# A change to a kernel

A Trainium2 kernel in Tile. Each change is traced through the code before it is run; then its result is given, and at the end why.

## The inputs

From the reference program:

~~~python
kernel_name = 'mk_xattn_ffn_d2_seqx_r4_4a0068'
~~~

The reference program's inputs, by name, type and shape:

~~~text
x: float32 [16, 256, 256]
ctx_1024: float32 [16, 256, 256]
mask_Bx1xSxS2_ik1: int32 [16, 1, 256, 256]
L0_xattn_W_out: float32 [256, 256]
L0_xattn_b_out: float32 [256]
L0_ffn_w1: float32 [1024, 256]
L0_ffn_b1: float32 [1024]
L0_ffn_w2: float32 [256, 1024]
L0_ffn_b2: float32 [256]
L1_xattn_Wq: float32 [256, 256]
L1_xattn_bq: float32 [256]
L1_xattn_Wk: float32 [256, 256]
L1_xattn_bk: float32 [256]
L1_xattn_Wv: float32 [256, 256]
L1_xattn_bv: float32 [256]
L1_xattn_Wo: float32 [256, 256]
L1_xattn_bo: float32 [256]
L1_ffn_Wfc_s: float32 [256, 1024]
L1_ffn_bfc_s: float32 [1024]
L1_ffn_Wproj_s: float32 [1024, 256]
L1_ffn_bproj_s: float32 [256]
L1_ffn_Wr: float32 [256, 8]
L1_ffn_Wfc: float32 [8, 256, 1024]
L1_ffn_bfc: float32 [8, 1024]
L1_ffn_Wproj: float32 [8, 1024, 256]
L1_ffn_bproj: float32 [8, 256]
~~~

## The kernel

This version passes the check below. Parts that the changes do not touch are left out, as marked.

~~~python
from contextlib import ExitStack
import concourse.bass as bass
import concourse.tile as tile
from concourse import bass_isa, mybir
from concourse._compat import with_exitstack
from concourse.masks import make_identity
F32 = mybir.dt.float32
BF16 = mybir.dt.bfloat16
I32 = mybir.dt.int32
U32 = mybir.dt.uint32
AF = mybir.ActivationFunctionType
ALU = mybir.AluOpType
# ... lines 13 to 15 left out
P = 128
# ... lines 17 to 21 left out
def tile_kernel(ctx: ExitStack, tc: tile.TileContext, io: dict, out: bass.AP):
    nc = tc.nc
    x_d, ctx_d, mask_d = io["x"], io["ctx_1024"], io["mask_Bx1xSxS2_ik1"]
    B, S, D = x_d.shape
    H, HD = 16, 16
    DC = D // P
    QT = S // P
    NT = B * QT
    F = io["L0_ffn_w1"].shape[0]
    FC = F // P
    NE = io["L1_ffn_Wr"].shape[1]
# ... lines 33 to 38 left out
    const = ctx.enter_context(tc.tile_pool(name="const", bufs=1))
    small = ctx.enter_context(tc.tile_pool(name="small", bufs=4))
    until_moe = ctx.enter_context(ExitStack())
    early = until_moe.enter_context(tc.tile_pool(name="early", bufs=1, side="right"))
    kx = until_moe.enter_context(tc.tile_pool(name="kx", bufs=3, side="right"))
# ... lines 44 to 52 left out
    ident = const.tile([P, P], F32, name="ident")
    make_identity(nc, ident)
# ... lines 55 to 57 left out
    nc.scalar.copy(ident16, ident)
# ... lines 59 to 68 left out
    woutT = early.tile([P, DC, D], F32, name="woutT")
# ... lines 70 to 72 left out
    def ln_stats(mv, t):
        st = small.tile([P, 6], F32, tag="bn", name=f"bn_{t}")
        nc.vector.bn_stats(st, x[:, t, :])
        nc.vector.bn_aggr(mv[:, t, :], st)
    def ln_rstd(rstd, mv, t0, n, who, by=1.0):
        ve = small.tile([P, n], F32, tag="ve", name=f"ve_{who}_{t0}")
        nc.vector.tensor_scalar(ve, mv[:, t0 : t0 + n, 1], LN_EPS, None, ALU.add)
        first = small.tile([P, n], I32, tag="r0", name=f"r0_{who}_{t0}")
        nc.vector.tensor_scalar(first, ve.bitcast(I32), -0.5, float(0x5F3759DF), ALU.mult, ALU.add)
        y = first.bitcast(F32)
        for i in range(3):
            last = i == 2
            k = by if last else 1.0
            u = small.tile([P, n], F32, tag="r1", name=f"r1_{who}_{t0}_{i}")
            nc.vector.tensor_mul(u, y, y)
            nc.vector.scalar_tensor_tensor(u, u, -0.5 * k, ve, ALU.mult, ALU.mult)
            z = rstd[:, t0 : t0 + n] if last else y
            nc.vector.scalar_tensor_tensor(z, u, 1.5 * k, y, ALU.add, ALU.mult)
    def ln_apply(dst, mv, rstd, t):
        nc.vector.tensor_scalar(
            dst, x[:, t, :], mv[:, t, 0:1], rstd[:, t : t + 1], ALU.subtract, ALU.mult
        )
    def new_stats(who):
        mv = const.tile([P, NT, 2], F32, tag="mv_" + who, name="mv_" + who)
        rstd = const.tile([P, NT], F32, tag="rstd_" + who, name="rstd_" + who)
        return mv, rstd
    mv0, rstd0 = new_stats("0")
    mv1, rstd1 = new_stats("1")
    mv2, rstd2 = new_stats("2")
    mv3, rstd3 = new_stats("3")
    rmax1 = early.tile([P, NT], F32, name="rmax1")
    wkq = early.tile([P, DC, D], F32, name="wkq")
    wvo = early.tile([P, DC, D], F32, name="wvo")
    bkq = early.tile([P, DC], F32, name="bkq")
    kbq = early.tile([P, DC], F32, name="kbq")
    bvo3 = early.tile([P, D], BF16, name="bvo3")
    csum = early.tile([P, DC, B], F32, name="csum")
    with tc.tile_pool(name="pa", bufs=2) as pa, tc.tile_pool(
        name="ps_w", bufs=3, space=PSUM
# ... lines 112 to 121 stand in the diff
        def prep_wout():
            wraw = pa.tile([P, DC, D], F32, tag="wout", bufs=1, name="wout_raw")
# ... lines 124 to 130 stand in the diff
                yield
        integers = {}
        def quant_weight(w_d, s, who):
            n_out, n_in = w_d.shape
            oc_n = n_out // P
            step = max(512 // n_in, 1)
            w = pa.tile([P, oc_n, n_in], F32, tag="wraw", bufs=1, name="w_" + who)
            nc.gpsimd.dma_start(w, w_d.rearrange("(c p) d -> p c d", p=P))
            yield
            for c in range(0, oc_n, step):
                nc.vector.tensor_reduce(
                    s[:, c : c + step],
                    w[:, c : c + step, :],
                    axis=AX.X,
                    op=ALU.max,
                    apply_absolute_value=True,
                )
                yield
            nc.vector.tensor_scalar(s, s, Q_EPS, 1.0 / 127.0, ALU.max, ALU.mult)
            r = small.tile([P, oc_n], F32, tag="wr" + who, bufs=1, name="r_" + who)
            nc.vector.reciprocal(r, s)
            for c in range(0, oc_n, step):
                for i in range(c, c + step):
                    nc.vector.tensor_scalar(
                        w[:, i, :], w[:, i, :], r[:, i : i + 1], MAGIC, ALU.mult, ALU.add
                    )
                yield
                part = w[:, c : c + step, :]
                nc.vector.tensor_scalar(part, part, MAGIC, -128.0, ALU.subtract, ALU.max)
                yield
            while who == "w2" and "w1_turned" not in integers:
                yield
            q = pa.tile([P, oc_n, n_in], BF16, tag="wq", bufs=1, name="q_" + who)
            for c in range(0, oc_n, step):
                nc.vector.tensor_scalar(
                    q[:, c : c + step, :], w[:, c : c + step, :], 127.0, None, ALU.min
                )
                if c + step < oc_n:
                    yield
            integers[who] = q
            yield
        def turn_weight(wT, who):
            while who not in integers:
                yield
            q = integers[who]
            oc_n, ic_n = q.shape[1], q.shape[2] // P
# ... lines 177 to 183 stand in the diff
                        )
                    nc.scalar.copy(wT[:, i0 : i0 + n, oc * P : (oc + 1) * P], tp)
                    if oc + 1 == oc_n and i0 + n == ic_n:
                        integers[who + "_turned"] = True
                    yield
# ... lines 189 to 214 stand in the diff
                        pw[:, c : c + 1],
                        aT[:, ec, c * P : (c + 1) * P],
                        bcol[:, at + ec : at + ec + 1],
                        start=(ec == 0),
                        stop=(ec == DC - 1),
                    )
            nc.scalar.copy(dst, pw)
            yield
        def pair_weights():
            wT = [
                pa.tile([P, DC, D], F32, tag="turned", bufs=2, name=f"turned{i}") for i in range(2)
            ]
            yield from turned(wq, wT[0], "wqT")
            yield from turned(wk, wT[1], "wkT")
            yield from product(wkq, wT[1], wT[0])
            yield from by_vector(bkq, wT[0], C_BK)
            yield from by_vector(kbq, wT[1], C_BQ)
            wvT = pa.tile([P, DC, D], F32, tag="turned", bufs=2, name="turned2")
            bvb = pa.tile([P, DC, P], F32, tag="dg", bufs=1, name="bvb")
            nc.vector.tensor_copy(
                bvb, bcol[:, C_BV : C_BV + DC].unsqueeze(2).to_broadcast([P, DC, P])
# ... lines 236 to 242 stand in the diff
                )
            left = pa.tile([P, D], F32, tag="bvo", bufs=1, name="bvo")
            nc.vector.tensor_tensor(left, pw, bo_row, ALU.add)
            nc.vector.memset(bvo3, 0.0)
            for i in range(3):
                part = pa.tile([P, D], BF16, tag="bvo_part", bufs=1, name=f"bvo_part{i}")
                nc.vector.tensor_copy(part, left)
                nc.vector.tensor_copy(bvo3[32 * i : 32 * i + 1, :], part[32 * i : 32 * i + 1, :])
                if i < 2:
                    nc.vector.tensor_tensor(left, left, part, ALU.subtract)
            yield
        def background():
            yield from prep_wout()
            yield from columns()
            yield from pair_weights()
            yield from turn_weight(w1T, "w1")
            yield from turn_weight(w2T, "w2")
        def integer_weights():
            yield from quant_weight(io["L0_ffn_w1"], sw1, "w1")
            yield from quant_weight(io["L0_ffn_w2"], sw2, "w2")
        def stats0(b0, b1):
            t0, t1 = b0 * QT, b1 * QT
            for t in range(t0, t1):
                ln_stats(mv0, t)
            ln_rstd(rstd0, mv0, t0, t1 - t0, "0", scale)
        def stats_ahead():
            yield
            yield
            for b0, b1 in [(3, 4)] + [(b, b + 2) for b in range(4, B, 2)]:
                for b in range(b0, b1):
                    for t in range(b * QT, (b + 1) * QT):
                        ln_stats(mv0, t)
                    yield
                ln_rstd(rstd0, mv0, b0 * QT, (b1 - b0) * QT, "0", scale)
                yield
                for _ in range(0 if b0 == 3 else 5):
                    yield
        G = H // 4
        HP = 32
        cxps = [pa.tile([P, QT, H, HP], F32, tag=f"cxp{i}", bufs=1, name=f"cxp{i}") for i in range(4)]
        qps = [pa.tile([P, QT, H, HP], F32, tag=f"qp{i}", bufs=1, name=f"qp{i}") for i in range(2)]
        def clear_context(t_, eng):
            eng.memset(t_, 0.0)
            for g in range(G):
                eng.memset(t_[:, :, 4 * g : 4 * g + 4, HD + g : HD + g + 1], 1.0)
            eng.memset(t_[:, :, :, HD + G : HD + G + 1], 1.0)
# ... lines 289 to 308 stand in the diff
                    nc.gpsimd.dma_start(
                        xs_d[j * ST : (j + 1) * ST, :].rearrange("(t p) d -> p t d", p=P), zero
                    )
        seqs, fetched = {}, {}
        order = {}
        def behind():
            return tc.issue_after(order["last"])
        def fetch(b):
            cx = pa.tile([P, QT, D], F32, tag="cx", bufs=2, name=f"cx{b}")
            nc.sync.dma_start(cx, ctx_d[b].rearrange("(t p) d -> p t d", p=P))
            mi = pa.tile([P, QT, S], I32, tag="mi", name=f"mi{b}")
            nc.sync.dma_start(mi, mask_d[b, 0].rearrange("(t p) k -> p t k", p=P))
            fetched[b] = cx, mi
        def prep(b):
            if b not in fetched:
# ... lines 324 to 329 stand in the diff
                clear_context(cxp, nc.gpsimd)
            spread = nc.gpsimd.tensor_copy(
                cxp[:, :, :, :HD], cx.rearrange("p t (h d) -> p t h d", d=HD)
            ).ins
            if b >= 2:
                clear_slots(3 * (b - 2), 3 * (b - 1), spread)
            mb = pa.tile([P, QT, S], BF16, tag="mb", bufs=3, name=f"mb{b}")
# ... lines 337 to 344 stand in the diff
                    ALU.mult,
                )
            if b == 0:
# ... lines 348 to 370 stand in the diff
            nc.scalar.copy(
# ... lines 372 to 381 stand in the diff
            qt, gp = divmod(r, 2)
# ... lines 383 to 389 stand in the diff
                        pr["kT"][rows, 2 * gp + g, :],
                        start=True,
                        stop=True,
                    )
            for j in range(4):
                for g in range(2):
                    h = 4 * (2 * gp + g) + j
                    junk = pa.tile([P, S], BF16, tag="junk", name=f"junk{b}_{r}_{h}")
                    order["last"] = nc.vector.tensor_tensor_reduce(
                        out=junk,
                        in0=sps[j // 2][:, j % 2, g, :],
                        in1=pr["mb"][:, qt, :],
                        scale=1.0,
                        scalar=-3.0e38,
                        op0=ALU.add,
                        op1=ALU.max,
                        accum_out=pr["mx"][:, qt, h : h + 1],
                    ).ins
        def shift(b):
            pr = seqs[b]
            mxc = mxcs[b % 2]
            if b < 2:
                nc.gpsimd.memset(mxc, 0.0)
            with tc.high_priority():
                nc.vector.tensor_scalar(
                    mxc[:, :, :, HD : HD + G],
                    pr["mx"].rearrange("p t (g j) -> p t j g", g=G),
                    -1.0,
# ... lines 418 to 424 stand in the diff
                )
# ... lines 426 to 435 stand in the diff
                order["last"] = done
            yield
        def weights(b, g, pTs):
            pr = seqs[b]
            tps = [ps_w.tile([P, 2, QT, S], F32, tag="w", name=f"st{b}_{g}_{i}") for i in range(2)]
            for k in range(QT):
                for j in range(4):
                    rows = slice(HP * j, HP * (j + 1))
                    nc.tensor.matmul(
                        tps[j // 2][:, j % 2, k, :],
                        pr["kT"][rows, g, k * P : (k + 1) * P],
                        pr["qT"][rows, g, :],
                        start=(k == 0),
                        stop=False,
                        skip_group_check=True,
                    )
            for i in range(2):
                for j in range(2):
                    nc.tensor.matmul(
                        tps[i][:, j].rearrange("p k q -> p (k q)"),
                        ident16,
                        pr["mbT"].rearrange("p k q -> p (k q)"),
                        start=False,
# ... lines 459 to 461 left out
            for i in range(2):
                pT = pa.tile([P, 2, QT, S], F32, tag="pT", bufs=4, name=f"pT{b}_{g}_{i}")
                nc.scalar.activation(pT, tps[i], AF.Exp)
                pTs.append(pT)
                yield
        def values(b, g, pTs):
            pr = seqs[b]
            if g == 0:
                pr["oT"] = pa.tile([P, G, S], F32, tag="oT", name=f"oT{b}")
            if g % 2 == 0:
                pr["o"] = ps_o.tile([P, 2, S], F32, tag="o", name=f"o{b}_{g}")
            for k in range(QT):
                for j in range(4):
                    nc.tensor.matmul(
                        pr["o"][HP * j : HP * (j + 1), g % 2, :],
                        pr["cxp"][:, k, 4 * g + j, :],
                        pTs[j // 2][:, j % 2, k, :],
                        start=(k == 0),
                        stop=(k == QT - 1),
                        skip_group_check=True,
                    )
            if g % 2 == 1:
                nc.scalar.copy(pr["oT"][:, g - 1 : g + 1, :], pr["o"])
        def finish(b):
# ... lines 486 to 531 stand in the diff
                yield
            nc.vector.tensor_reduce(
                rmax1[:, b * QT : (b + 1) * QT],
                x[:, b * QT : (b + 1) * QT, :],
                axis=AX.X,
                op=ALU.max,
            )
            yield
        def piece(gen):
            if gen is not None:
                next(gen, None)
        nc.scalar.activation(warm, ones[:, 0:1], AF.Exp)
        stats0(0, 1)
        first_prep = prep(0)
        piece(first_prep)
        load_x(1, 2)
        for _ in range(3):
            piece(first_prep)
        largest(0, 0)
        piece(first_prep)
        with behind():
            stats0(1, 2)
        first_prep = prep(1)
        piece(first_prep)
        largest(0, 1)
        piece(first_prep)
        piece(first_prep)
        fetch(2)
        load_x(2, 5)
        fetch(3)
# ... lines 562 to 571 left out
        n_rows = sum(n for _, n in vecs)
        brows = early.tile([n_rows, P], F32, name="brows")
        at, cols = 0, []
        for v_d, n in vecs:
            nc.sync.dma_start(brows[at : at + n, :], v_d.rearrange("(r q) -> r q", q=P))
            cols.append(at)
            at += n
        bcol = const.tile([P, n_rows], F32, name="bcol")
# ... lines 580 to 603 left out
        iota_l = early.tile([B, S], F32, name="iota_l")
        nc.gpsimd.iota(
            iota_l, pattern=[[1, S]], base=0, channel_multiplier=0, allow_small_or_imprecise_dtypes=True
# ... lines 607 to 622 left out
        before = const.tile([P, P], F32, name="before")
# ... lines 624 to 638 left out
        bfc8 = const.tile([NE, F], F32, name="bfc8")
        nc.gpsimd.dma_start(bfc8, io["L1_ffn_bfc"])
        zero = early.tile([P, ST // P, XW], F32, name="zero")
        nc.gpsimd.memset(zero, 0.0)
        nc.gpsimd.iota(
            zero[:, :, 0],
            pattern=[[2 * P, ST // P]],
            base=2 * NT * P,
            channel_multiplier=2,
            allow_small_or_imprecise_dtypes=True,
        )
        rest = background()
        piece(rest)
        ints = integer_weights()
        piece(ints)
        ahead = stats_ahead()
        for _ in shift(0):
            pass
        with behind():
            stats0(2, 3)
        load_x(5, 9)
        pend = None
        for b in range(B + 1):
            nxt = prep(b + 2) if b + 2 < B else rest
# ... lines 663 to 672 stand in the diff
                    n, ([n + 5] if n + 5 < 4 * B else [], [])
# ... lines 674 to 687 stand in the diff
                for m in later:
                    largest(*divmod(m, 4))
                with behind():
                    piece(ahead)
                    if r < 3:
                        piece(past)
                    if b > 0 and r != 2:
                        piece(ints)
                if r == 0 and b % 4 == 0 and b + 9 < B:
                    load_x(b + 9, b + 13)
        for _ in summary(B - 1):
            pass
        for _ in rest:
            pass
    def all_max(dst, src, who):
        nc.gpsimd.partition_all_reduce(dst, src, P, bass_isa.ReduceOp.max)
    sc = ctx.enter_context(tc.tile_pool(name="sc", bufs=1))
    gp = until_moe.enter_context(tc.tile_pool(name="gp", bufs=1, side="right"))
    cTs = [
        (kx if b < 4 else gp).tile([P, QT * XW], F32, tag=f"cT{b}", bufs=1, name=f"cT{b}")[:, : DC * S].rearrange(
            "p (c s) -> p c s", c=DC
        )
        for b in range(B)
# ... lines 711 to 713 left out
    gT = gq.tile([P, B, DC, S], F32, name="gT")
    with tc.tile_pool(name="pb", bufs=2) as pb, tc.tile_pool(
        name="ps_h", bufs=2, space=PSUM
    ) as ps_h, tc.tile_pool(name="ps_b", bufs=2, space=PSUM) as ps_b, tc.tile_pool(
        name="ps_y", bufs=2, space=PSUM
    ) as ps_y:
        ln_rstd(rstd1, mv1, 0, NT, "1")
        g0 = sc.tile([P, NT], F32, name="g0")
        nc.vector.tensor_tensor(g0, rmax1, mv1[:, :, 0], ALU.subtract)
        nc.vector.tensor_mul(g0, g0, rstd1)
        g1 = sc.tile([P, 1], F32, name="g1")
        nc.vector.tensor_reduce(g1, g0, axis=AX.X, op=ALU.max)
        s_in = sc.tile([P, 1], F32, name="s_in")
        all_max(s_in, g1, "in")
        nc.vector.tensor_scalar(s_in, s_in, Q_EPS, 1.0 / 255.0, ALU.max, ALU.mult)
        r_in = sc.tile([P, 1], F32, name="r_in")
        nc.vector.reciprocal(r_in, s_in)
        s1 = sc.tile([P, FC], F32, name="s1")
        nc.vector.tensor_scalar(s1, sw1, s_in, None, ALU.mult)
        bq1 = sc.tile([P, FC], F32, name="bq1")
        nc.vector.reciprocal(bq1, s1)
# ... lines 735 to 738 left out
        nc.vector.tensor_scalar(rq, rstd1, r_in, None, ALU.mult)
        qT = pb.tile([P, DC, NT * P], BF16, tag="qT", bufs=1, name="qT")
        hmax = sc.tile([P, FC, NB], F32, name="hmax")
        def first(blk, ph, fc):
            for c in range(DC):
                nc.tensor.matmul(
                    ph,
                    w1T[:, c, fc * P : (fc + 1) * P],
                    qT[:, c, blk * 512 : (blk + 1) * 512],
# ... lines 748 to 750 left out
        def keys1(b):
            cx = kx.tile([P, QT, D], F32, tag="cx", name=f"ck{b}")
            nc.sync.dma_start(cx, ctx_d[b].rearrange("(t p) d -> p t d", p=P))
            tp = ps_b.tile([P, DC, QT, P], F32, tag="b", name=f"ctp{b}")
            for c in range(DC):
                for t in range(QT):
                    nc.tensor.transpose(tp[:, c, t, :], cx[:, t, c * P : (c + 1) * P], ident)
# ... lines 758 to 765 left out
            pk = ps_b.tile([P, DC, S], F32, tag="b", name=f"pk{b}")
            for oc in range(DC):
                for ic in range(DC):
                    nc.tensor.matmul(
                        pk[:, oc, :],
                        wkq[:, ic, oc * P : (oc + 1) * P],
# ... lines 772 to 775 left out
            for oc in range(DC):
                nc.scalar.activation(
                    gT[:, b, oc, ::-1], pk[:, oc, :], AF.Identity, bias=bkq[:, oc : oc + 1]
                )
        def values1(b, pool, tag):
# ... lines 781 to 791 left out
            nc.scalar.copy(cTs[b], pv)
        keyed = iter(range(B))
        for _ in range(4):
            keys1(next(keyed))
        valued = iter(range(B))
        for _ in range(4):
            values1(next(valued), ps_b, "b")
        for blk in range(NB):
# ... lines 800 to 806 left out
            for c in range(DC):
                tp = ps_b.tile([P, TB, P], BF16, tag="b", name=f"qtp{blk}_{c}")
                for i in range(TB):
                    nc.tensor.transpose(tp[:, i, :], qi[:, i, c * P : (c + 1) * P], ident16)
                nc.scalar.copy(
                    qT[:, c, blk * 512 : (blk + 1) * 512], tp.rearrange("p i q -> p (i q)")
                )
            for f0 in range(0, FC, 2):
                ph = ps_h.tile([P, 2, 512], F32, tag="h", name=f"ph1_{blk}_{f0}")
                for f in range(2):
                    first(blk, ph[:, f, :], f0 + f)
# ... lines 818 to 832 left out
        nc.vector.tensor_scalar(s_h, s_h, Q_EPS, 1.0 / 255.0, ALU.max, ALU.mult)
        r_h = sc.tile([P, 1], F32, name="r_h")
        nc.vector.reciprocal(r_h, s_h)
        a1 = sc.tile([P, FC], F32, name="a1")
        nc.vector.tensor_scalar(a1, s1, r_h, None, ALU.mult)
        c1 = sc.tile([P, FC], F32, name="c1")
        nc.vector.tensor_scalar(c1, bq1, r_h, None, ALU.mult)
        s2 = sc.tile([P, DC], F32, name="s2")
        nc.vector.tensor_scalar(s2, sw2, s_h, None, ALU.mult)
        bq2 = sc.tile([P, DC], F32, name="bq2")
        nc.vector.reciprocal(bq2, s2)
# ... lines 844 to 846 left out
        def hidden(blk, hq, f0):
            ph = ps_h.tile([P, 2, 512], F32, tag="h", name=f"ph2_{blk}_{f0}")
            for f in range(2):
                fc = f0 + f
                first(blk, ph[:, f, :], fc)
                h32 = pb.tile([P, 512], F32, tag="h32", bufs=4, name=f"h32_{blk}_{fc}")
# ... lines 853 to 860 left out
        def second(blk, hq):
            yT = pb.tile([P, DC, 512], F32, tag="yT", name=f"yT{blk}")
            for c in range(DC):
                py = ps_y.tile([P, 512], F32, tag="y", name=f"py{blk}_{c}")
# ... lines 865 to 876 left out
            for i0 in range(0, TB, 2):
                t = blk * TB + i0
                tp = ps_b.tile([P, 2, D], F32, tag="b", name=f"ytp{blk}_{i0}")
                for i in range(2):
                    for c in range(DC):
                        nc.tensor.transpose(
                            tp[:, i, c * P : (c + 1) * P],
                            yT[:, c, (i0 + i) * P : (i0 + i + 1) * P],
                            ident,
# ... lines 886 to 889 left out
                if i0 + 2 == TB:
# ... lines 891 to 911 left out
    W = S + P
# ... lines 913 to 916 left out
    ps_r = banks.enter_context(tc.tile_pool(name="ps_r", bufs=1, space=PSUM))
    pr = ps_r.tile([B, S], F32, tag="r", name="pr")
    with tc.tile_pool(name="pc", bufs=2) as pc:
        def diagonals(b, skew):
            nc.tensor.matmul(
                pr, zsel[:, B - 1 - b : 2 * B - 1 - b], skew, start=(b == 0), stop=(b == B - 1)
            )
        queue = []
        for _ in range(3):
            values1(next(valued), ps_c, "c")
        for blk in range(NB):
# ... lines 928 to 931 left out
            for c in range(DC):
                tp = ps_c.tile([P, BPB, QT, P], F32, tag="c", name=f"x2tp{blk}_{c}")
                for i in range(TB):
                    nc.tensor.transpose(
                        tp[:, i // QT, i % QT, :], xn[:, i, c * P : (c + 1) * P], ident
                    )
                nc.vector.tensor_copy(
                    q[:, c, :, :S], tp.rearrange("p b t q -> p b (t q)")
                )
                nc.scalar.copy(q[:, c, :, S:], tp[:, :, 0, :])
            for i in range(BPB):
                b = blk * BPB + i
                pm = ps_d.tile([P, S], F32, tag="d", name=f"pm{b}")
                n = 0
                for j in range(QT):
                    for c in range(DC):
                        nc.tensor.matmul(
                            pm,
                            gT[:, b, c, j * P : (j + 1) * P],
                            q[:, c, i, j * P : j * P + S],
# ... lines 952 to 956 left out
                nc.vector.tensor_copy(m[:, :S], pm)
                nc.scalar.copy(m[:, S:], pm[:, :P])
                nc.sync.dma_start(md[b], m)
                skew = pc.tile([P, S], F32, tag="skew", bufs=5, name=f"skew{b}")
                src = md[b]
                nc.sync.dma_start(skew, bass.AP(src.tensor, src.offset, [[W + 1, P], [1, S]]))
# ... lines 963 to 967 left out
        for _ in range(2):
# ... lines 969 to 971 left out
    until_keys.close()
    with tc.tile_pool(name="pt", bufs=1) as pc:
        r = pc.tile([B, S], F32, tag="r", bufs=1, name="r")
        pk = ps_d.tile([B, 1], F32, tag="d", name="pconst")
        bkb = pc.tile([P, DC, B], F32, name="bkb")
        for c in range(DC):
            nc.vector.tensor_scalar(
                bkb[:, c, :],
                bcol[:, C_BK + c : C_BK + c + 1].to_broadcast([P, B]),
                float(S),
                None,
                ALU.mult,
# ... lines 984 to 997 left out
        nc.vector.tensor_scalar(kconst, pk, 1.0 / D, None, ALU.mult)
        nc.vector.tensor_scalar(r, pr, kconst, None, ALU.add)
        pm = ps_r.tile([B, S], F32, tag="r", name="pmean")
# ... lines 1001 to 1003 left out
        ordered.close()
        mean = pc.tile([B, S], F32, tag="mean", bufs=1, name="mean")
# ... lines 1006 to 1012 left out
        sel = pc.tile([B, S], F32, tag="sel", bufs=1, name="sel")
# ... lines 1014 to 1018 left out
        off = pc.tile([B, S], F32, tag="off", bufs=1, name="off")
        nc.vector.tensor_scalar(off, sel, -1.0, 3.0e38, ALU.add, ALU.mult)
        z = pc.tile([B, S], F32, tag="z", bufs=1, name="z")
# ... lines 1022 to 1028 left out
        nc.vector.reciprocal(zs, zs)
        cw = pc.tile([B, 2, S], F32, tag="cw", bufs=1, name="cw")
        for i in range(2):
            nc.vector.tensor_scalar(cw[:, i, ::-1], z, zs, None, ALU.mult)
        cd = dram.tile([B, 2 * S], F32, name="cd")
        nc.sync.dma_start(cd, cw.rearrange("b i s -> b (i s)"))
    late = ctx.enter_context(tc.tile_pool(name="late", bufs=1))
    with tc.tile_pool(name="pe", bufs=2) as pc:
# ... lines 1037 to 1039 left out
        def delays(b):
            cm = pc.tile([P, QT, S], F32, tag="cm", bufs=3, name=f"cm{b}")
            src = cd[b]
            nc.sync.dma_start(
                cm, bass.AP(src.tensor, src.offset, [[1, P], [P, QT], [1, S]])
# ... lines 1045 to 1055 left out
            xb = x[:, b * QT : (b + 1) * QT, :]
            nc.vector.tensor_tensor(xb, po, xb, ALU.add)
            for t in range(QT):
                ln_stats(mv3, b * QT + t)
        def norm3(blk):
            ln_rstd(rstd3, mv3, blk * TB, TB, "3")
            xn = []
            for b in range(blk * BPB, (blk + 1) * BPB):
                rows = (kx if b < 4 else gp).tile(
                    [P, QT, XW], F32, tag=f"cT{b}", bufs=1, name=f"xn3_{b}"
                )
                nc.gpsimd.iota(
                    rows[:, :, 0],
# ... lines 1069 to 1073 left out
                xn3.append(rows)
                xn += [rows[:, t, 1 : 1 + D] for t in range(QT)]
            for i in range(TB):
                ln_apply(xn[i], mv3, rstd3, blk * TB + i)
            for c in range(DC):
                tp = ps_c.tile([P, TB, P], F32, tag="c", name=f"x3tp{blk}_{c}")
                for i in range(TB):
                    nc.tensor.transpose(tp[:, i, :], xn[i][:, c * P : (c + 1) * P], ident)
# ... lines 1082 to 1102 left out
    banks.close()
# ... lines 1104 to 1106 left out
    md_ = ctx.enter_context(tc.tile_pool(name="md_", bufs=1))
# ... lines 1108 to 1114 left out
    iob = iota_e.unsqueeze(1).to_broadcast([P, NT, NE])
    hot = [md_.tile([P, NT, NE], F32, name=f"hot{k}") for k in range(2)]
    for k in range(2):
        nc.vector.tensor_tensor(
            hot[k], iob, if8[:, :, k : k + 1].to_broadcast([P, NT, NE]), ALU.is_equal
# ... lines 1120 to 1123 left out
    while step < NT:
        nxt = md_.tile([P, NT, NE], F32, tag="scan", bufs=2, name=f"scan{step}")
        nc.vector.tensor_copy(nxt[:, :step, :], cur[:, :step, :])
        nc.vector.tensor_tensor(nxt[:, step:, :], cur[:, step:, :], cur[:, : NT - step, :], ALU.add)
        cur, step = nxt, 2 * step
# ... lines 1129 to 1136 left out
    nc.vector.tensor_scalar(
        nn[:, 0, :], cnt[:, 1, :], 1.0 / ST, -(ST - 1) / 2 / ST, ALU.mult, ALU.add
    )
    nc.vector.tensor_scalar(
        nn[:, 1, :], cnt[:, 1, :], 1.0 / HT, (HT - 1) / 2 / HT, ALU.mult, ALU.add
    )
    nc.vector.tensor_scalar(nn, nn, MAGIC, MAGIC, ALU.add, ALU.subtract)
    nc.vector.tensor_scalar(nn[:, 0, :], nn[:, 0, :], 2.0, None, ALU.mult)
    nc.vector.tensor_tensor(nn[:, 1, :], nn[:, 1, :], nn[:, 0, :], ALU.subtract)
    at = md_.tile([P, 2, NE + 1], F32, name="at")
    nc.vector.memset(at[:, :, 0:1], 0.0)
    for e in range(1, NE + 1):
        nc.vector.tensor_tensor(at[:, :, e], at[:, :, e - 1], nn[:, :, e - 1], ALU.add)
    nc.vector.tensor_scalar(at[:, 1, :], at[:, 1, :], at[:, 0, NE : NE + 1], None, ALU.add)
    nc.vector.tensor_tensor(
        rank, rank, cnt[:, 0, :].unsqueeze(1).to_broadcast([P, NT, NE]), ALU.add
    )
    full = md_.tile([P, NE], F32, name="full")
    nc.vector.tensor_scalar(full, nn[:, 0, :], float(HT), None, ALU.mult)
    move = md_.tile([P, NE], F32, name="move")
    nc.vector.tensor_tensor(move, at[:, 1, :NE], at[:, 0, :NE], ALU.subtract)
    nc.vector.scalar_tensor_tensor(move, move, float(HT), full, ALU.mult, ALU.subtract)
    past = md_.tile([P, NT, NE], F32, name="past")
    nc.vector.tensor_tensor(past, rank, full.unsqueeze(1).to_broadcast([P, NT, NE]), ALU.is_ge)
    nc.vector.tensor_tensor(past, past, move.unsqueeze(1).to_broadcast([P, NT, NE]), ALU.mult)
    nc.vector.tensor_tensor(rank, rank, past, ALU.add)
    nc.vector.tensor_scalar(full, at[:, 0, :NE], float(HT), None, ALU.mult)
    nc.vector.tensor_tensor(rank, rank, full.unsqueeze(1).to_broadcast([P, NT, NE]), ALU.add)
    slot = md_.tile([P, 2, NT], F32, name="slot")
    pick = md_.tile([P, NT, NE], F32, name="pick")
    for k in range(2):
        nc.vector.tensor_tensor(pick, rank, hot[k], ALU.mult)
# ... lines 1169 to 1174 left out
    for i in range(2):
        nc.vector.tensor_tensor(
            ge,
            iota_j.unsqueeze(2).to_broadcast([P, MT, NE]),
            at[:, i, :NE].unsqueeze(1).to_broadcast([P, MT, NE]),
# ... lines 1180 to 1182 left out
    nc.vector.tensor_scalar(ej, n2[:, 1, :], 0.0, float(-NE), ALU.is_gt, ALU.mult)
# ... lines 1184 to 1192 left out
    nc.vector.reciprocal(gw[:, :, 0], gw[:, :, 1])
    nc.vector.tensor_tensor(gw[:, :, 1], gw[:, :, 0], ed, ALU.mult)
# ... lines 1195 to 1223 left out
    with tc.tile_pool(name="pd", bufs=2) as pd:
        first_acts = []
        def hidden_part(wf, rhs, bias, name, n=ST):
            hT = pd.tile([P, FC, ST], F32, tag="hT", bufs=3, name="hT" + name)
            acts = []
            for fc in range(FC):
                ph = ps_f.tile([P, ST], F32, tag="f", name=f"pf{name}_{fc}")[:, :n]
# ... lines 1231 to 1255 left out
        def shared_proj(u, hT):
# ... lines 1257 to 1270 left out
            nc.vector.tensor_tensor(
                xu, xu, bps_row.unsqueeze(1).to_broadcast([P, 2, D]), ALU.add
            )
        def routed_fc(j):
# ... lines 1275 to 1288 left out
            nc.sync.dma_start(bj, io["L1_ffn_bproj"][bass.ds(e, 1), :].to_broadcast([P, D]))
# ... lines 1290 to 1302 left out
            for c in range(DC):
                for t in range(nt):
                    nc.tensor.transpose(tp[:, c, t, :], xj[:, t, 1 + c * P : 1 + (c + 1) * P], ident)
# ... lines 1306 to 1310 left out
        def routed_proj(j, wp, bj, xj, hT):
# ... lines 1312 to 1323 left out
            done = nc.vector.tensor_tensor(
                yj[:, :nt, :],
                po[:, :nt, :],
                bj.unsqueeze(1).to_broadcast([P, nt, D]),
                ALU.add,
            ).ins
            to = pe.tile([P, 2], U32, tag="to", bufs=6, name=f"to{j}")
            with tc.issue_after(done):
# ... lines 1332 to 1356 left out
        until_moe.close()
# ... lines 1358 to 1369 left out
        def combine(u):
# ... lines 1371 to 1380 left out
            for t in range(2):
                for k in range(2):
                    nc.vector.scalar_tensor_tensor(
# ... lines 1384 to 1387 left out
                        ALU.mult,
# ... lines 1389 to 1396 left out
        pend, done = None, 0
        for n, u in enumerate(range(U0, NU)):
# ... lines 1399 to 1403 left out
            for v in range(done, upto):
                combine(v)
                leave(v)
            done = max(done, upto)
        shared_proj(*pend)
        for v in range(done, NU):
# ... lines 1410 to 1421 left out
def kernel(**inputs):
# ... lines 1423 to 1429 left out
    for name in _INS:
        a = _np.ascontiguousarray(inputs[name])
        arrays[f"in_{name}_dram"] = a
        io[name] = nc.dram_tensor(
            f"in_{name}_dram", a.shape, _mybir.dt.from_np(a.dtype), kind="ExternalInput"
        ).ap()
    outs = []
    for i, (shape, dtype) in enumerate(_OUTS):
        dt = _mybir.dt.from_np(_np.dtype(dtype))
        outs.append(nc.dram_tensor(f"out_{i}_dram", shape, dt, kind="ExternalOutput").ap())
# ... lines 1440 to 1444 left out
~~~

## The check

Each version is built for the chip and then run in the instruction-level simulator with its race detector on. The run must end, and the outputs must be finite and agree with the reference within bounds. A version can fail by a data race, a semaphore race, a deadlock, NaN or inf, wrong values, a read of memory that it has not written, or a refusal by the build. The simulator fills memory that was never written with NaN and refuses most reads of bytes that still belong to an earlier tile. Tile gives a tile its slot at its first write; tiles of one tag take their slots in the order in which the code first writes them, while other ready work may be reordered; a deadlock over slots is found when the kernel is built. The race detector takes semaphore waits and drains, with what follows from them, as order. Queue order serves between TensorE's matmuls and transposes, except in the row-tile case below; on another engine it does not order a compute instruction's write after an earlier compute instruction's read, whatever the distance. It also counts as data races, when nothing orders them, two engines on one PSUM bank and 32-partition quadrant, reads included; two matmuls from different row tiles of one tiling mode into one bank and quadrant; and two Pool instructions in which different Q7 cores both read or both write the same 16 partitions, the cores being counted from each operand's start partition. A wait on an engine's compute instruction covers its earlier compute instructions. Most reads of SBUF or PSUM bytes last written under another tensor's name are refused, padding included.

## Change 1, to the kernel above

~~~diff
--- before.py
+++ after.py
@@ -112,10 +112,22 @@
     ) as ps_w, tc.tile_pool(name="ps_o", bufs=1, space=PSUM) as ps_o, tc.tile_pool(
         name="ps_m", bufs=1, space=PSUM
     ) as ps_m, tc.manual_schedule(engines={mybir.EngineType.PE}):
-        def mtile(shape, name, dtype=F32):
-            return ps_m.tile(shape, dtype, tag="m", name=name)
+        halves = ps_m.tile([P, 2, 2 * P], F32, name="half")
+        used = [0]
+        def mtile(shape, dtype=F32):
+            used[0] += 1
+            half = halves[:, used[0] % 2, :]
+            if dtype != F32:
+                half = half.bitcast(dtype)
+            n = 1
+            for k in shape[1:]:
+                n *= k
+            half = half[:, :n]
+            dims = "abc"[: len(shape) - 1]
+            sizes = dict(zip(dims[1:], shape[2:]))
+            return half.rearrange(f"p ({' '.join(dims)}) -> p {' '.join(dims)}", **sizes)
         def columns():
-            bt = mtile([P, n_rows], "bt")
+            bt = mtile([P, n_rows])
             nc.tensor.transpose(bt, brows, ident[:n_rows, :n_rows])
             nc.scalar.copy(bcol, bt)
             yield
@@ -124,7 +136,7 @@
             nc.gpsimd.dma_start(wraw, io["L0_xattn_W_out"].rearrange("(c p) d -> p c d", p=P))
             yield
             for ec in range(DC):
-                tp = mtile([P, DC, P], f"wo_t{ec}")
+                tp = mtile([P, DC, P])
                 for dc in range(DC):
                     nc.tensor.transpose(tp[:, dc, :], wraw[:, ec, dc * P : (dc + 1) * P], ident)
                 nc.scalar.copy(woutT[:, :, ec * P : (ec + 1) * P], tp)
@@ -177,7 +189,7 @@
             for oc in range(oc_n):
                 for i0 in range(0, ic_n, 4):
                     n = min(4, ic_n - i0)
-                    tp = mtile([P, n, P], f"wt_{who}_{oc}_{i0}", BF16)
+                    tp = mtile([P, n, P], BF16)
                     for i in range(n):
                         nc.tensor.transpose(
                             tp[:, i, :], q[:, oc, (i0 + i) * P : (i0 + i + 1) * P], ident16
@@ -189,26 +201,26 @@
         sw2 = early.tile([P, DC], F32, name="sw2")
         def turned(w, wT, who):
             for ec in range(DC):
-                tp = mtile([P, DC, P], f"{who}_t{ec}")
+                tp = mtile([P, DC, P])
                 for c in range(DC):
                     nc.tensor.transpose(tp[:, c, :], w[:, c, ec * P : (ec + 1) * P], ident)
                 nc.scalar.copy(wT[:, ec, :], tp.rearrange("p c q -> p (c q)"))
                 yield
         def product(dst, aT, b_):
-            pw = mtile([P, DC, D], dst.name + "_p")
             for c in range(DC):
+                pw = mtile([P, D])
                 for ec in range(DC):
                     nc.tensor.matmul(
-                        pw[:, c, :],
+                        pw,
                         aT[:, ec, c * P : (c + 1) * P],
                         b_[:, ec, :],
                         start=(ec == 0),
                         stop=(ec == DC - 1),
                     )
-            nc.scalar.copy(dst, pw)
-            yield
+                nc.scalar.copy(dst[:, c, :], pw)
+                yield
         def by_vector(dst, aT, at):
-            pw = mtile([P, DC], dst.name + "_p")
+            pw = mtile([P, DC])
             for c in range(DC):
                 for ec in range(DC):
                     nc.tensor.matmul(
@@ -236,7 +248,7 @@
             )
             yield from turned(wv, wvT, "wvT")
             yield from product(wvo, wvT, wo)
-            pw = mtile([P, D], "bvo_p")
+            pw = mtile([P, D])
             for ec in range(DC):
                 nc.tensor.matmul(
                     pw, bvb[:, ec, :], wo[:, ec, :], start=(ec == 0), stop=(ec == DC - 1)
@@ -289,20 +301,35 @@
         clear_context(cxps[0], nc.vector)
         clear_context(cxps[1], nc.vector)
         nc.gpsimd.memset(qps[0], 0.0)
+        keep = pa.tile([P, 1], F32, tag="keep", bufs=1, name="keep")
+        nc.vector.memset(keep, 0.0)
+        for j in range(P // HP):
+            nc.vector.memset(keep[HP * j : HP * j + HD, :], 1.0)
         mxcs = [pa.tile([P, QT, 4, HP], F32, tag=f"mxc{i}", bufs=1, name=f"mxc{i}") for i in range(2)]
         def turn(dst, src, g0, name):
-            tp = mtile([P, 2, QT, P], f"{name}_tp")
-            for g in range(2):
+            for g in range(g0, g0 + 2):
+                tp = mtile([P, QT, P])
                 for t in range(QT):
                     nc.tensor.transpose(
-                        tp[:, g, t, :],
-                        src[:, t, 4 * (g0 + g) : 4 * (g0 + g) + 4, :].rearrange("p h d -> p (h d)"),
+                        tp[:, t, :],
+                        src[:, t, 4 * g : 4 * g + 4, :].rearrange("p h d -> p (h d)"),
                         ident,
                     )
-            nc.scalar.copy(
-                dst[:, g0 : g0 + 2, :].rearrange("p g s -> p (g s)"),
-                tp.rearrange("p g t q -> p (g t q)"),
-            )
+                nc.scalar.copy(dst[:, g, :], tp.rearrange("p t q -> p (t q)"))
+        def turn_close(dst, src, name):
+            close = pa.tile([P, DC, S], F32, tag="close", name=f"close_{name}")
+            for c in range(DC):
+                tp = mtile([P, QT, P])
+                for t in range(QT):
+                    nc.tensor.transpose(tp[:, t, :], src[:, t, c * P : (c + 1) * P], ident)
+                nc.scalar.copy(close[:, c, :], tp.rearrange("p t q -> p (t q)"))
+            for j in range(G):
+                for h in range(2):
+                    at = h * P // 2 + HD * j
+                    nc.sync.dma_start(
+                        dst[HP * j : HP * j + HD].rearrange("d (c h) s -> d c h s", h=2)[:, :, h],
+                        close[at : at + HD],
+                    )
         def clear_slots(j0, j1, after):
             with tc.issue_after(after):
                 for j in range(j0, min(j1, NCLR)):
@@ -324,6 +351,10 @@
                 fetch(b)
             cx, mi = fetched.pop(b)
             cxp, qp = cxps[b % 4], qps[b % 2]
+            near = b >= 3
+            qn = qp.rearrange("p t h d -> p (t h d)")[:, : QT * D].rearrange(
+                "p (t d) -> p t d", t=QT
+            )
             if b == 1:
                 nc.gpsimd.memset(qp, 0.0)
             if 2 <= b < 4:
@@ -337,8 +368,8 @@
             for t in range(QT):
                 tt = b * QT + t
                 last = (nc.vector if b == 0 else nc.gpsimd).tensor_scalar(
-                    qp[:, t, :, :HD],
-                    x[:, tt, :].rearrange("p (h d) -> p h d", d=HD),
+                    qn[:, t, :] if near else qp[:, t, :, :HD],
+                    x[:, tt, :] if near else x[:, tt, :].rearrange("p (h d) -> p h d", d=HD),
                     mv0[:, tt, 0:1],
                     rstd0[:, tt : tt + 1],
                     ALU.subtract,
@@ -348,23 +379,27 @@
                 order["last"] = last.ins
             with behind():
                 nc.vector.tensor_scalar(mb, mi, 0.0, MASKED, ALU.is_equal, ALU.mult)
-            if b > 1 and b + 2 < B:
+            if b == 2:
                 fetch(b + 2)
             kT = pa.tile([P, G, S], F32, tag="kT", bufs=3, name=f"kT{b}")
             qT = pa.tile([P, G, S], F32, tag="qT", bufs=3, name=f"qT{b}")
             mbT = pa.tile([P, QT, S], BF16, tag="mbT", bufs=3, name=f"mbT{b}")
             mx = small.tile([P, QT, H], F32, tag="mx", name=f"mx{b}")
             seqs[b] = dict(cxp=cxp, qp=qp, mb=mb, mbT=mbT, kT=kT, qT=qT, mx=mx)
-            turn(kT, cxp, 0, f"kT0_{b}")
-            yield
-            turn(kT, cxp, 2, f"kT2_{b}")
-            yield
+            if near:
+                turn_close(kT, cx, f"kT{b}")
+                yield
+            else:
+                turn(kT, cxp, 0, f"kT{b}")
+                yield
+                turn(kT, cxp, 2, f"kT{b}")
+                yield
             if b == 0:
-                turn(qT, qp, 0, f"qT0_{b}")
-                yield
-                turn(qT, qp, 2, f"qT2_{b}")
-                yield
-            tp = mtile([P, QT, QT, P], f"mtp{b}", BF16)
+                turn(qT, qp, 0, f"qT{b}")
+                yield
+                turn(qT, qp, 2, f"qT{b}")
+                yield
+            tp = mtile([P, QT, QT, P], BF16)
             for k in range(QT):
                 for t in range(QT):
                     nc.tensor.transpose(tp[:, k, t, :], mb[:, t, k * P : (k + 1) * P], ident16)
@@ -372,10 +407,15 @@
                 mbT.rearrange("p k q -> p (k q)"), tp.rearrange("p k t q -> p (k t q)")
             )
             yield
-            if b > 0:
-                turn(qT, qp, 0, f"qT0_{b}")
-                yield
-                turn(qT, qp, 2, f"qT2_{b}")
+            if near:
+                turn_close(qT, qn, f"qT{b}")
+                if b + 2 < B:
+                    fetch(b + 2)
+                yield
+            elif b > 0:
+                turn(qT, qp, 0, f"qT{b}")
+                yield
+                turn(qT, qp, 2, f"qT{b}")
                 yield
         def largest(b, r):
             pr = seqs[b]
@@ -383,7 +423,7 @@
             sps = [ps_w.tile([P, 2, 2, S], F32, tag="w", name=f"sp{b}_{r}_{j}") for j in range(2)]
             for g in range(2):
                 for j in range(4):
-                    rows = slice(HP * j, HP * (j + 1))
+                    rows = slice(HP * j, HP * j + HD)
                     nc.tensor.matmul(
                         sps[j // 2][:, j % 2, g, :],
                         pr["qT"][rows, 2 * gp + g, qt * P : (qt + 1) * P],
@@ -418,7 +458,7 @@
                     None,
                     ALU.mult,
                 )
-            tp = mtile([P, QT, P], f"mxtp{b}")
+            tp = mtile([P, QT, P])
             for t in range(QT):
                 nc.tensor.transpose(
                     tp[:, t, :], mxc[:, t].rearrange("p j c -> p (j c)"), ident
@@ -426,10 +466,12 @@
             with tc.high_priority():
                 for gs in (slice(0, 1), slice(1, G)) if b == 0 else (slice(0, G),):
                     to = pr["qT"][:, gs, :]
-                    done = nc.vector.tensor_tensor(
+                    done = nc.vector.scalar_tensor_tensor(
                         to,
                         to,
+                        keep,
                         tp.rearrange("p t q -> p (t q)").unsqueeze(1).to_broadcast(to.shape),
+                        ALU.mult,
                         ALU.add,
                     ).ins
             if b == 0:
@@ -486,46 +528,48 @@
             pr = seqs.pop(b)
             o = pa.tile([P, QT, H, HD], F32, tag="o", name=f"on{b}")
             for t in range(QT):
-                tp = mtile([P, H, HP], f"otp{b}_{t}")
-                for g in range(G):
-                    nc.tensor.transpose(
-                        tp[:, 4 * g : 4 * g + 4, :].rearrange("p h d -> p (h d)"),
-                        pr["oT"][:, g, t * P : (t + 1) * P],
-                        ident,
-                    )
-                ri = small.tile([P, H], F32, tag="ri", name=f"ri{b}_{t}")
-                with tc.high_priority():
-                    nc.vector.reciprocal(ri, tp[:, :, HD + G])
-                    nc.vector.tensor_tensor(
-                        o[:, t],
-                        tp[:, :, :HD],
-                        ri.unsqueeze(2).to_broadcast([P, H, HD]),
-                        ALU.mult,
-                    )
-                yield
-            tp = mtile([P, DC, QT, P], f"ontp{b}")
+                for g0 in range(0, G, 2):
+                    hs = slice(4 * g0, 4 * g0 + 8)
+                    tp = mtile([P, 8, HP])
+                    for g in range(2):
+                        nc.tensor.transpose(
+                            tp[:, 4 * g : 4 * g + 4, :].rearrange("p h d -> p (h d)"),
+                            pr["oT"][:, g0 + g, t * P : (t + 1) * P],
+                            ident,
+                        )
+                    ri = small.tile([P, 8], F32, tag="ri", name=f"ri{b}_{t}_{g0}")
+                    with tc.high_priority():
+                        nc.vector.reciprocal(ri, tp[:, :, HD + G])
+                        nc.vector.tensor_tensor(
+                            o[:, t, hs],
+                            tp[:, :, :HD],
+                            ri.unsqueeze(2).to_broadcast([P, 8, HD]),
+                            ALU.mult,
+                        )
+                yield
+            onT = pa.tile([P, DC, QT, P], F32, tag="onT", name=f"onT{b}")
             for c in range(DC):
+                tp = mtile([P, QT, P])
                 for t in range(QT):
                     nc.tensor.transpose(
-                        tp[:, c, t, :],
+                        tp[:, t, :],
                         o[:, t].rearrange("p h d -> p (h d)")[:, c * P : (c + 1) * P],
                         ident,
                     )
-            onT = pa.tile([P, DC, QT, P], F32, tag="onT", name=f"onT{b}")
-            nc.scalar.copy(onT, tp)
+                nc.scalar.copy(onT[:, c], tp)
             yield
-            pp = mtile([P, QT, D], f"pp{b}")
-            for t in range(QT):
-                for c in range(DC):
-                    nc.tensor.matmul(
-                        pp[:, t, :], onT[:, c, t, :], woutT[:, c, :], start=(c == 0), stop=(c == DC - 1)
-                    )
             xb = x[:, b * QT : (b + 1) * QT, :]
             for t in range(QT):
                 nc.gpsimd.tensor_tensor(xb[:, t, :], xb[:, t, :], bout_row, ALU.add)
-            with tc.high_priority():
-                nc.vector.tensor_tensor(xb, pp, xb, ALU.add)
-            yield
+            for t in range(QT):
+                pp = mtile([P, D])
+                for c in range(DC):
+                    nc.tensor.matmul(
+                        pp, onT[:, c, t, :], woutT[:, c, :], start=(c == 0), stop=(c == DC - 1)
+                    )
+                with tc.high_priority():
+                    nc.vector.tensor_tensor(xb[:, t, :], pp, xb[:, t, :], ALU.add)
+                yield
         def summary(b):
             for t in range(QT):
                 ln_stats(mv1, b * QT + t)
@@ -663,10 +707,19 @@
             fin = finish(b - 1) if b > 0 else None
             shf = shift(b + 1) if b + 1 < B else None
             past = summary(b - 2) if b > 1 else None
-            jobs = [(nxt, nxt, nxt), (nxt, fin, fin), (nxt, fin, fin), (rest, shf, rest)]
+            jobs = [
+                ((nxt,), (), (nxt, fin)),
+                ((nxt,), (), (fin, rest)),
+                ((fin,), (), (fin,)),
+                ((shf,), (rest,), (fin,)),
+            ]
             if b == 0:
-                first = first_prep
-                jobs[:3] = [(None, None, first), (nxt, nxt, nxt), (nxt, nxt, rest)]
+                jobs = [
+                    ((), (), (first_prep,)),
+                    ((nxt,), (nxt,), (nxt,)),
+                    ((nxt,), (nxt,), (rest,)),
+                    ((rest,), (shf,), (rest,)),
+                ]
             for r in range(4):
                 n = 4 * b + r
                 front, later = {0: ([], [4]), 1: ([5], [6])}.get(
@@ -674,14 +727,17 @@
                 )
                 for m in front:
                     largest(*divmod(m, 4))
-                piece(jobs[r][0])
+                for job in jobs[r][0]:
+                    piece(job)
                 if pend is not None:
                     values(*pend)
-                piece(jobs[r][1])
+                for job in jobs[r][1]:
+                    piece(job)
                 pend = (b, r, []) if b < B else None
                 wts = weights(*pend) if b < B else None
                 piece(wts)
-                piece(jobs[r][2])
+                for job in jobs[r][2]:
+                    piece(job)
                 piece(wts)
                 if n == 0:
                     piece(first_prep)
~~~

### Trace

1. The diff, hunk by hunk.
- `mtile`: one PSUM tile `halves` [P, 2, 256] fp32, handed out by alternating halves.
- `columns`, `prep_wout`, `turn_weight`, `turned`, `by_vector`, `bvo_p`: call sites only.
- `product`: one `pw` [P, D] per `c`, with a copy and a yield each.
- New `keep` [P, 1]; `turn` per group; new `turn_close` with tile tag `close` and 8 SP DMAs into partition slices of `dst`.
- `prep`: `near = b >= 3`; `qn` is a dense view of `qp`; `fetch` moves; `kT` and `qT` come from `turn_close` when near.
- `largest`: rows narrowed to HD.
- `shift`: the add becomes `to * keep + tp`.
- `finish`: split by `g0`, `c` and `t`.
- Job tables re-dealt.

2. Sizes. H·HD = 256 = D, so DC = 2. `divmod(r, 2)` over r = 0..3 gives QT = 2, S = 256. G = 4, HP = 32. `halves` is 2·256·4 = 2048 bytes per partition, one bank.

3. Does every request fit a half of 256 fp32 or 512 bf16? [P, DC, P] = 256, [P, D] = 256, [P, QT, P] = 256, [P, 8, HP] = 256. The bf16 requests are [P, 4, P] = 512 and [P, QT, QT, P] = 512. `n_rows` is a partition count of `brows`, at most 128. All fit.

4. Do both halves in one bank collide or lose accumulation bits? The Trainium skill's "PSUM — Partial Sum Buffer" states that different addresses in one bank and quadrant still collide, and that a first matmul clears the bits of the whole bank. Both halves belong to one tensor, and Tile serialises same-bank pairs of two engines within a tensor. Each accumulation group (`product`, `by_vector`, `pw`, `pp`) issues all its matmuls with no yield inside, under a manual PE schedule, so no foreign `start=True` falls within a group. Each `mtile` result is also consumed before the next yield, so a half is never handed out while a read of it is still to be traced.

5. Does `turn_close` place heads correctly? `close[p, c, :]` is feature c·128 + p, so head 8c + p//16. Partition `at = 64h + 16j` holds head 8c + 4h + j. The destination is `dst[32j : 32j+16]` at group g = 2c + h, which is head 4g + j = 8c + 4h + j. For j = 3, h = 1, c = 1: source partitions 112..127, head 15, destination rows 96..111 of group 3. The mapping agrees.

6. Which rows of `kT{b}` are written when near? `turn_close` writes partitions 0–15, 32–47, 64–79 and 96–111 only. The old `turn` wrote all 128 partitions from `cxp`, whose columns HD..HP−1 hold the zeros and ones of `clear_context`: `eng.memset(t_[:, :, 4 * g : 4 * g + 4, HD + g : HD + g + 1], 1.0)`. Those became rows 32j + 16 + g of `kT[:, g, :]`, the ones that multiply the −max rows that `shift` adds to `qT`.

7. Who reads rows 32j+16..32j+31 of `kT`? `largest` no longer does: `rows = slice(HP * j, HP * j + HD)`. `weights` is unchanged: `rows = slice(HP * j, HP * (j + 1))` with `pr["kT"][rows, g, k * P : (k + 1) * P]`. For b = 0, 1, 2, `turn` writes all rows of `kT0`, `kT1` and `kT2`. With `tag="kT", bufs=3`, `kT3` takes the slot of `kT0`. Its rows 16–31 of each quadrant were last written under the name `kT0`. The values are the right ones, but no printed line writes them under `kT3`. The check refuses most reads of bytes last written under another tensor's name, this one by a matmul included, so `weights(3, 0)` is refused.

8. Is there an earlier such read on `qT`? `qT3` takes the slot of `qT0` (`tag="qT", bufs=3`) and `turn_close(qT, qn, ...)` writes the same 64 partitions. `shift(3)` runs at b = 2, r = 3, with `to = pr["qT"][:, gs, :]` on all 128 partitions as both output and first input. Multiplying by `keep` = 0 cancels the value arithmetically, yet the instruction still reads rows 16–31 of each quadrant, which belong to `qT0`. This read comes before `weights(3, 0)` at b = 3, r = 0, and is refused in the same way.

9. Is `prep(3)` complete before its first use? A near `prep` has three pieces: `kT`, `mbT`, `qT`. At b = 1, `nxt = prep(3)` gets two pieces in r = 0 and one in r = 1, before `values`. The front list is keyed on n + 5: `largest(3, 0)` is m = 12 at n = 7 (b = 1, r = 3), after both. `finish` has 2 + 1 + 2 = 5 pieces, and `fin` appears five times in the table. `prep(2)` at b = 0 has five pieces and six `nxt` entries; `largest(2, 0)` is m = 8 at n = 3. B ≥ 4 follows from `fetch(3)`, so b = 3 is reached.

10. Does the `cx` slot chain deadlock? `tag="cx", bufs=2`. `cx4` is fetched in `prep(2)` after the `spread` of `cx2`, its last reader. `cx5` is fetched at the end of `prep(3)`, after `turn_close(kT, cx, ...)` has read `cx3`. `cx6` follows `prep(4)` likewise. Each release precedes the write that needs it.

11. Is `qn` safe? It is the first QT·D = 512 elements of `qp`, a persistent tile, written by `tensor_scalar` and read by the transposes in full. From b = 3 on the padded layout is never read again, so the lost zeros are harmless.

12. Are the new operands legal? The `keep` memsets start at partitions 0, 32, 64, 96 with 16 partitions. The `scalar_tensor_tensor` has one PSUM tensor input and an SBUF scalar starting at partition 0 like `to`. The DMAs move SBUF to SBUF with partitions in dim 0 and 1 KiB runs. `largest` uses K = 16 from the same start partitions as before, so row tiles and banks keep their positions; the Trainium skill does not say that a 16-row operand is refused.

13. Does SBUF hold `close`? It adds DC·S·4 = 2048 bytes × 2 bufs = 4 KiB per partition, plus `keep`. The pool totals depend on lines left out, so the sum cannot be formed. This leaves a small chance of a build refusal.

14. Weighing. The reads of steps 8 and 7 occur on every schedule: `shift(3)` reads rows of `qT3` that only `qT0` wrote, then `weights(3, 0)` reads rows of `kT3` that only `kT0` wrote. A build refusal over space, or a bank conflict in `halves`, is possible but not shown by the printed lines. The forecast is a refused read of another tile's bytes, first in `shift(3)`.

Verdict before the run: it reads memory that it has not written, or goes out of bounds (chance of passing: 6 in 100).

### Result

The version read memory that it had not written, or went out of bounds.

~~~text
RuntimeError: Attempt to read data for sbuf tensor qT3_839 (id: 206) accessed memory that's potentially conflicting with
  - qT0_181 (line 385, id: 52)
~~~

## Trying a fix

Step 8 found it: `qT3_839` (id 206) is the tile that `shift(3)` reads whole, and `qT0_181` (id 52, line 385) is the earlier user of its slot. Step 7 covers `kT`. The repair must keep the padding rows under one name across sequences.

~~~diff
--- before.py
+++ after.py
@@ -307,4 +307,6 @@
             nc.vector.memset(keep[HP * j : HP * j + HD, :], 1.0)
         mxcs = [pa.tile([P, QT, 4, HP], F32, tag=f"mxc{i}", bufs=1, name=f"mxc{i}") for i in range(2)]
+        kTs = [pa.tile([P, G, S], F32, tag=f"kTs{i}", bufs=1, name=f"kTs{i}") for i in range(3)]
+        qTs = [pa.tile([P, G, S], F32, tag=f"qTs{i}", bufs=1, name=f"qTs{i}") for i in range(3)]
         def turn(dst, src, g0, name):
             for g in range(g0, g0 + 2):
@@ -382,6 +384,5 @@
             if b == 2:
                 fetch(b + 2)
-            kT = pa.tile([P, G, S], F32, tag="kT", bufs=3, name=f"kT{b}")
-            qT = pa.tile([P, G, S], F32, tag="qT", bufs=3, name=f"qT{b}")
+            kT, qT = kTs[b % 3], qTs[b % 3]
             mbT = pa.tile([P, QT, S], BF16, tag="mbT", bufs=3, name=f"mbT{b}")
             mx = small.tile([P, QT, H], F32, tag="mx", name=f"mx{b}")
~~~

Three lasting tiles each for `kT` and `qT` take the bytes of the old slots. `turn` fills every row of all three at b = 0 to 2; later the ones in `kT` stay and `keep` cancels the finite old maxima in `qT`. The reads by `weights(b - 1, 3)` are traced before `prep(b + 2)` writes, so Tile can order the reuse. A race or a wrong value in the later, not yet simulated sequences remains the main risk. Chance of passing: 77 in 100.

The patched version passed the check.

The run confirms that owning the rows under lasting names cures the refused read, in the simulator and not on a chip. The values computed stay the same; the patch makes Tile's tracking cover the carried rows. By the printed code, the first write of `qT3` or `kT3` already waited for the last use of the tile before it in the slot, and the leftover rows already held usable values. So the patch changes which name owns those rows and quiets the check; it mends no value that the code shows to be wrong. It gives up no part of the change. "The repair must keep the padding rows under one name" is too strong: writing them afresh in each `qT{b}` and `kT{b}` would also supply them. The `kT` half was not tested alone.

## Why change 1 failed

The deciding rule comes from the check: a new tile inherits nothing, and most reads of bytes last written under another tensor's name are refused. Before the change `turn` wrote all 128 partitions of each `qT{b}` and `kT{b}`, so the full-height reads in `shift` and `weights` were safe. By the code the leftovers are finite and multiplied by 0 in `qT`, and the right constants in `kT`; neither version was run on a chip.

The trace in hindsight. Step 8 decided it, and the order it gives, `shift(3)` before `weights(3, 0)`, fits the message, which names tensors but no reading instruction. One count in step 9 is false: at `b == 0` the job table holds five `nxt` entries (three at r = 1, two at r = 2), not six. `prep(2)` has five pieces, so it still ends before `largest(2, 0)` at n = 3 and the step's conclusion stands.

Step 7's refusal in `weights(3, 0)` was not shown by a run, since the read of `qT3` stopped the first one; the patched version has no such read.

Step 13 rested on left-out lines; the build accepted the space, as the failing version reached the simulator. The 16-row operands of step 12 were accepted too. Step 4 relied on Tile serialising the shared bank of `halves`; the patched version keeps that code and passed with the race detector on, which settles the check only, not the chip.

To carry over. When a change shrinks the write that fills a rotating pool tile to some of its partitions, list every reader of that tile and compare partition ranges; multiplying by zero is still a read. Rows that a reader needs beyond the shrunken write can be written again in each new tile or carried over in a tile allocated once, under one name.
